# A change to a kernel

A Trainium2 kernel in raw Bass. Each change is traced through the code before it is run; then its result is given, and at the end why.

## The inputs

From the reference program:

~~~python
kernel_name = 'mk_dlrm_tower_d1_rec_r8_e3bb91'
~~~

The reference program's inputs, by name, type and shape:

~~~text
r_bottom_output: float32 [2048, 128]
ids: int32 [2048, 26]
tbl_0: float32 [125000, 128]
tbl_1: float32 [12500, 128]
tbl_2: float32 [12500, 128]
tbl_3: float32 [1000, 128]
tbl_4: float32 [1000, 128]
tbl_5: float32 [12500, 128]
tbl_6: float32 [1250, 128]
tbl_7: float32 [12500, 128]
tbl_8: float32 [12500, 128]
tbl_9: float32 [1000, 128]
tbl_10: float32 [1250, 128]
tbl_11: float32 [12500, 128]
tbl_12: float32 [12500, 128]
tbl_13: float32 [1000, 128]
tbl_14: float32 [1000, 128]
tbl_15: float32 [12500, 128]
tbl_16: float32 [1250, 128]
tbl_17: float32 [1000, 128]
tbl_18: float32 [1250, 128]
tbl_19: float32 [12500, 128]
tbl_20: float32 [1000, 128]
tbl_21: float32 [1000, 128]
tbl_22: float32 [1000, 128]
tbl_23: float32 [1000, 128]
tbl_24: float32 [1000, 128]
tbl_25: float32 [1000, 128]
W_top1: float32 [479, 512]
b_top1: float32 [512]
W_top2: float32 [512, 256]
b_top2: float32 [256]
W_top3: float32 [256, 1]
~~~

## The kernel

This version passes the check below.

~~~python
from contextlib import ExitStack
import concourse.bass as bass
from concourse import mybir
P = 128
D = 128
BATCH = 2048
TABLES = 26
SLOTS = TABLES + 1
BLOCK_TILES = 4
BLOCKS = BATCH // (P * BLOCK_TILES)
TILES = BLOCKS * BLOCK_TILES
BLOCK = P * BLOCK_TILES
HIDDEN1, HIDDEN2 = 512, 256
M1, M2 = HIDDEN1 // P, HIDDEN2 // P
ONEHOT = [3, 4, 9, 13, 14, 17, 20, 21]
ONEHOT_ROWS = 1000
CHUNKS = 8
ACT_CHUNK = 5
ROW_PARTS = ONEHOT_ROWS // CHUNKS
NH = len(ONEHOT)
GATHERED = [f for f in range(TABLES) if f not in ONEHOT]
NG = len(GATHERED)
SLOT_TABLES = GATHERED + ONEHOT
EXTRA = 4
EXTRA_TILES = 3
EXTRA_SAMPLES = P * EXTRA_TILES
FIRST_ONEHOT = ONEHOT + GATHERED[NG - EXTRA:]
GROUP = 4
GROUPS = -(-NG // GROUP)
SIZES = [min(GROUP, NG - GROUP * g) for g in range(GROUPS)]
BLOCK_GROUPS = BLOCK_TILES * GROUPS
LEFT = NG - EXTRA
FIRST_SIZES = [GROUP] * (GROUPS - 2) + [LEFT - GROUP * (GROUPS - 2) - 1, 1]
assert all(0 < n <= m for n, m in zip(FIRST_SIZES, SIZES))
RING = 2
QUADRANT = 32
GRAM = SLOTS - 1
TABLE_RING = 4
TABLES_AHEAD = TABLE_RING - 1
COLUMNS_FROM = [15, 19, 23, 11]
PAIR_TILES = 4
COLUMN_ROWS = [c + PAIR_TILES - 1 for c in COLUMNS_FROM]
ASIDE = 10
ASIDE_MOVES = [(7, 4, 10), (3, 4, 6), (1, 2, 2)]
FREE_ROW = QUADRANT * 3 + COLUMN_ROWS[3]
assert FREE_ROW + sum(n for _, _, n in ASIDE_MOVES) == P
K1 = PAIR_TILES + 1
F32 = mybir.dt.float32
F32R = mybir.dt.float32r
I32 = mybir.dt.int32
ALU = mybir.AluOpType
ACT = mybir.ActivationFunctionType
def dlrm_tower(nc, xT, ids, onehot_ids, row_numbers, gathered, onehot_tables, w1, b1, w2, b2, w3, out):
    with ExitStack() as ctx:
        def sb(name, shape, dt=F32):
            return ctx.enter_context(nc.sbuf_tensor(name, shape, dt))
        def psum(name, shape):
            return ctx.enter_context(nc.psum_tensor(name, shape, F32))
        def sem(name):
            return ctx.enter_context(nc.semaphore(name))
        identity = sb("identity", [P, P])
        index = [sb(f"index{h}", [P, 2 * NG], I32) for h in range(2)]
        rows = sb("rows", [P, RING, NG, D])
        features = sb("features", [P, BLOCK_TILES, P, SLOTS])
        bottom = sb("bottom", [P, BLOCK])
        bottom_hi = sb("bottom_hi", [P, BLOCK], F32R)
        bottom_lo = sb("bottom_lo", [P, BLOCK], F32R)
        row_number = sb("row_number", [P, CHUNKS + 2])
        distance = sb("distance", [P, BLOCK])
        table_raw = sb("table_raw", [P, 2, CHUNKS, D])
        table_hi = sb("table_hi", [P, TABLE_RING, CHUNKS, D], F32R)
        table_lo = sb("table_lo", [P, TABLE_RING, CHUNKS, D], F32R)
        wanted = sb("wanted", [P, 2, BLOCK], I32)
        pairs = sb("pairs", [P, 2, PAIR_TILES, P])
        aside = sb("aside", [P, 2, ASIDE, P])
        pairs_hi = sb("pairs_hi", [P, PAIR_TILES, BLOCK], F32R)
        pairs_lo = sb("pairs_lo", [P, PAIR_TILES, BLOCK], F32R)
        w1_hi = sb("w1_hi", [P, K1, HIDDEN1], F32R)
        w1_lo = sb("w1_lo", [P, K1, HIDDEN1], F32R)
        w2_hi = sb("w2_hi", [P, M1, HIDDEN2], F32R)
        w2_lo = sb("w2_lo", [P, M1, HIDDEN2], F32R)
        b1_sb = sb("b1_sb", [P, M1])
        b2_sb = sb("b2_sb", [P, M2])
        w3_sb = sb("w3_sb", [P, M2])
        h1 = sb("h1", [P, 2, BLOCK])
        y_sb = sb("y_sb", [1, BLOCK])
        onehot = sb("onehot", [P, CHUNKS, BLOCK], F32R)
        h1_hi = onehot[:, 0:M1]
        h1_lo = onehot[:, M1:2 * M1]
        h2 = aside[:, 1].rearrange("p c n -> p (c n)")[:, 0:M2 * BLOCK].rearrange("p (m n) -> p m n", m=M2)
        w1_raw = aside[:].rearrange("p r c n -> p (r c n)").rearrange("p (k n) -> p k n", k=K1)
        w2_raw = h1[:].rearrange("p r n -> p (r n)").rearrange("p (k n) -> p k n", k=M1)
        turned = psum("turned", [P, 2, GROUP, P])
        gram = psum("gram", [P, 2, P // 4, QUADRANT])
        acc = psum("acc", [P, 2, BLOCK])
        index_landed = [sem(f"index_landed{h}") for h in range(2)]
        rows_landed = [[sem(f"rows_landed{r}_{g}") for g in range(GROUPS)] for r in range(RING)]
        bottom_landed = sem("bottom_landed")
        raw_landed = [sem(f"raw_landed{r}") for r in range(2)]
        wanted_landed = [sem(f"wanted_landed{r}") for r in range(2)]
        w1_landed = sem("w1_landed")
        w2_landed = sem("w2_landed")
        small_landed = sem("small_landed")
        row_number_landed = sem("row_number_landed")
        aside_landed = [sem(f"aside_landed{r}") for r in range(2)]
        out_landed = sem("out_landed")
        identity_zero = sem("identity_zero")
        identity_ready = sem("identity_ready")
        transposed = sem("transposed")
        grammed = sem("grammed")
        onehot_used = sem("onehot_used")
        accumulated = sem("accumulated")
        turned_out = sem("turned_out")
        act_regrouped = sem("act_regrouped")
        acc_out = sem("acc_out")
        table_high = sem("table_high")
        distance_ready = sem("distance_ready")
        act_chunk_ready = sem("act_chunk_ready")
        weights_high = sem("weights_high")
        dve_regrouped = sem("dve_regrouped")
        table_split = sem("table_split")
        onehot_ready = sem("onehot_ready")
        weights_split = sem("weights_split")
        cleared = sem("cleared")
        slot0_ready = sem("slot0_ready")
        bottom_high = sem("bottom_high")
        bottom_split = sem("bottom_split")
        pairs_high = sem("pairs_high")
        pairs_split = sem("pairs_split")
        h1_high = sem("h1_high")
        h1_split = sem("h1_split")
        gate = {name: sem(f"gate_{name}") for name in ("sp", "pool", "act")}
        PRIME_TRANSPOSED = RING * GROUPS
        PRIME_TURNED = 2
        PRIME_GRAMMED = BLOCK_TILES
        PRIME_REGROUPED = 2
        PRIME_PAIRS = 2
        PRIME_H1 = 2
        PRIME_OUT = 16
        MLP_FILLS = M1 + M2 + 1
        ACT_QUADRANTS = (2, 3, 3, 3)
        def fills_before(b):
            return b * (NH + MLP_FILLS) + NH + EXTRA
        def fills_before_round(r):
            return 0 if isinstance(r, int) and r == 0 else fills_before(r - 1)
        def tables_of(r):
            return NH + EXTRA if isinstance(r, int) and r == 0 else NH
        def tables_before(r):
            return 0 if isinstance(r, int) and r == 0 else r * NH + EXTRA
        def landed(r, i):
            half = i % 2
            before = 0 if isinstance(r, int) and r == 0 else r * ((NH + 1 - half) // 2) + (EXTRA + 1 - half) // 2
            return 16 * (before + i // 2 + 1)
        def samples_of(r, i):
            return slice(0, BLOCK if i < NH else EXTRA_SAMPLES)
        def group_of(b, q, g):
            first = isinstance(b, int) and b == 0 and q < EXTRA_TILES
            sizes = FIRST_SIZES if first else SIZES
            return sum(sizes[:g]), sizes[g]
        def rows_count(b, q, g):
            if isinstance(b, int) and b == 0 and q < EXTRA_TILES:
                return 16 * FIRST_SIZES[g] * (q // 2 + 1)
            short = len(range(q % 2, EXTRA_TILES, 2))
            return 16 * (SIZES[g] * (2 * b + q // 2 + 1) - short * (SIZES[g] - FIRST_SIZES[g]))
        def at_least(eng, semaphore, count):
            if not (isinstance(count, int) and count <= 0):
                eng.wait_ge(semaphore, count)
        def gated(eng, name, semaphore, count):
            at_least(eng, semaphore, count)
            if not isinstance(count, int):
                eng.sem_inc(gate[name], 1)
        block = ctx.enter_context(nc.Block())
        @block.sync
        def _(sp):
            def load_raw(r, i):
                at_least(sp, table_split, tables_before(r) + (i - 1 if i >= 2 else 0))
                sp.dma_start(table_raw[0:ROW_PARTS, i % 2], onehot_tables[i].rearrange("(p c) d -> p c d", c=CHUNKS)
                             ).then_inc(raw_landed[i % 2], 16)
            def load_wanted(r, i):
                used = tables_before(r) + (i - 1 if i >= 2 else 0)
                gated(sp, "sp", onehot_ready, used * (CHUNKS - 1))
                gated(sp, "sp", act_chunk_ready, used)
                sp.dma_start(wanted[:, i % 2, :], onehot_ids[i:i + 1, bass.ds(r * BLOCK, BLOCK)].to_broadcast([P, BLOCK])
                             ).then_inc(wanted_landed[i % 2], 16)
            def load_bottom(b):
                gated(sp, "sp", bottom_split, b)
                sp.dma_start(bottom[:], xT[:, bass.ds(b * BLOCK, BLOCK)]).then_inc(bottom_landed, 16)
            def load_index(b, h):
                gated(sp, "sp", transposed, (b - 1) * BLOCK_GROUPS + (2 * h + 2) * GROUPS + PRIME_TRANSPOSED)
                sp.dma_start(index[h][:], ids[bass.ds(b, 1), h].rearrange("o p i -> (o p) i")).then_inc(
                    index_landed[h], 16)
            def move_aside(b, q):
                sp.wait_ge(act_regrouped, b * BLOCK_TILES + q + 1 + PRIME_REGROUPED)
                sp.wait_ge(dve_regrouped, b * BLOCK_TILES + q + 1 + PRIME_REGROUPED)
                row = FREE_ROW
                for c, columns, n in ASIDE_MOVES:
                    sp.dma_start(pairs[row:row + n, q % 2, 0:columns, :],
                                 aside[0:n, q % 2, c - 1:c - 1 + columns, :]).then_inc(aside_landed[q % 2], 16)
                    row += n
            sp.dma_start(index[0][:], ids[0, 0]).then_inc(index_landed[0], 16)
            load_wanted(0, 0)
            sp.dma_start(row_number[:], row_numbers).then_inc(row_number_landed, 16)
            load_raw(0, 1)
            load_wanted(0, 1)
            sp.dma_start(index[1][:], ids[0, 1]).then_inc(index_landed[1], 16)
            load_raw(0, 2)
            load_wanted(0, 2)
            load_raw(0, 3)
            for i in range(3, NH + EXTRA):
                load_wanted(0, i)
                if i == 3:
                    load_raw(0, 4)
                if i + 2 < NH + EXTRA:
                    load_raw(0, i + 2)
                if i == NH - 1:
                    load_bottom(0)
                if i == NH:
                    sp.dma_start(w1_raw, w1).then_inc(w1_landed, 16)
                if i == NH + 1:
                    sp.dma_start(w2_raw, w2).then_inc(w2_landed, 16)
                    for to, of in ((b1_sb, b1), (b2_sb, b2), (w3_sb, w3)):
                        sp.dma_start(to[:], of).then_inc(small_landed, 16)
            with sp.Fori(0, BLOCKS - 1) as b:
                for i in range(2):
                    load_raw(b + 1, i)
                    load_wanted(b + 1, i)
                load_index(b + 1, 0)
                load_bottom(b + 1)
                move_aside(b, 0)
                move_aside(b, 1)
                load_raw(b + 1, 2)
                move_aside(b, 2)
                load_raw(b + 1, 3)
                load_wanted(b + 1, 2)
                move_aside(b, 3)
                load_raw(b + 1, 4)
                load_index(b + 1, 1)
                for i in range(3, NH):
                    load_wanted(b + 1, i)
                    if i + 2 < NH:
                        load_raw(b + 1, i + 2)
            for q in range(BLOCK_TILES):
                move_aside(BLOCKS - 1, q)
            sp.wait_ge(out_landed, 16 * BLOCKS + PRIME_OUT)
        @block.gpsimd
        def _(pool):
            pool.memset(identity[:], 0.0).then_inc(identity_zero, 1)
            pool.wait_ge(identity_zero, 1)
            pool.affine_select(out=identity[:], in_=identity[:], compare_op=ALU.not_equal, fill=1.0,
                               base=0, pattern=[[-1, P]], channel_multiplier=1).then_inc(identity_ready, 1)
            def look_up_tile(b, q):
                if q % 2 == 0:
                    pool.wait_ge(index_landed[q // 2], b * 16 + 16)
                for g in range(GROUPS):
                    if g == 0:
                        gated(pool, "pool", transposed, b * BLOCK_GROUPS + q * GROUPS + 2)
                    if g == 2:
                        gated(pool, "pool", transposed, b * BLOCK_GROUPS + (q + 1) * GROUPS)
                    first, n = group_of(b, q, g)
                    for f in range(first, first + n):
                        at = (q % 2) * NG + f
                        pool.indirect_dma_start(
                            out=rows[:, q % RING, f, :], out_offset=None, in_=gathered[f],
                            in_offset=bass.IndirectOffsetOnAxis(ap=index[q // 2][:, at:at + 1], axis=0),
                        ).then_inc(rows_landed[q % RING][g], 16)
            for q in range(BLOCK_TILES):
                look_up_tile(0, q)
            with pool.Fori(1, BLOCKS) as b:
                for q in range(BLOCK_TILES):
                    look_up_tile(b, q)
        TURN_SAMPLES = 16
        TURN_TABLE = NH - GROUPS - 1
        TURN_STEPS = (1, 3)
        FIRST_TURNS = {2 + n: (n // GROUPS, n % GROUPS) for n in range(2 * GROUPS)}
        TURNS = {TURN_TABLE + g: (BLOCK_TILES, g) for g in range(GROUPS)}
        @block.tensor
        def _(pe):
            pe.sem_inc(transposed, PRIME_TRANSPOSED)
            pe.sem_inc(grammed, PRIME_GRAMMED)
            def transpose_group(b, q, g):
                n = q * GROUPS + g
                pe.wait_ge(rows_landed[q % RING][g], rows_count(b, q, g))
                pe.wait_ge(turned_out, b * BLOCK_GROUPS + n - 1 + PRIME_TURNED)
                first, size = group_of(b, q, g)
                for i in range(size):
                    last = pe.transpose(turned[:, n % 2, i, :], rows[:, q % RING, first + i, :], identity[:])
                last.then_inc(transposed, 1)
            def onehot_lookups(r):
                for i in range(tables_of(r)):
                    base = fills_before_round(r)
                    at_least(pe, acc_out, base if i == 0 else base + i - 1)
                    at_least(pe, table_split, tables_before(r) + i + 1)
                    samples = samples_of(r, i)
                    for c in range(CHUNKS):
                        if c != ACT_CHUNK:
                            pe.wait_ge(onehot_ready, (tables_before(r) + i) * (CHUNKS - 1) + c
                                       + (1 if c < ACT_CHUNK else 0))
                        else:
                            pe.wait_ge(act_chunk_ready, tables_before(r) + i + 1)
                        to, of = acc[:, i % 2, samples], onehot[0:ROW_PARTS, c, samples]
                        pe.matmul(to, table_hi[0:ROW_PARTS, i % TABLE_RING, c, :], of, start=(c == 0), stop=False)
                        last = pe.matmul(to, table_lo[0:ROW_PARTS, i % TABLE_RING, c, :], of,
                                         start=False, stop=(c == CHUNKS - 1))
                        if c < CHUNKS - 1:
                            last.then_inc(onehot_used, 1)
                        if c == CHUNKS // 2:
                            if isinstance(r, int):
                                if i in FIRST_TURNS:
                                    transpose_group(0, *FIRST_TURNS[i])
                            elif i in TURNS:
                                transpose_group(r - 1, *TURNS[i])
                    last.then_inc(accumulated, 1)
            def gram_tile(b, q, turn=None):
                pe.wait_ge(turned_out, b * BLOCK_GROUPS + (q + 1) * GROUPS + PRIME_TURNED)
                pe.wait_ge(act_regrouped, b * BLOCK_TILES + q - 1 + PRIME_REGROUPED)
                pe.wait_ge(dve_regrouped, b * BLOCK_TILES + q - 1 + PRIME_REGROUPED)
                for i in range(P):
                    at = QUADRANT * (i % 4)
                    last = pe.matmul(gram[at:at + GRAM, q % 2, i // 4, 0:GRAM],
                                     features[:, q, i, 0:GRAM], features[:, q, i, 1:SLOTS], start=True, stop=True)
                    if turn and (i + 1) % TURN_SAMPLES == 0 and (i + 1) // TURN_SAMPLES <= GROUPS:
                        turn((i + 1) // TURN_SAMPLES - 1)
                last.then_inc(grammed, 1)
            def product(to, w_hi, w_lo, x_hi, x_lo, first, last):
                pe.matmul(to, w_hi, x_hi, start=first, stop=False)
                pe.matmul(to, w_hi, x_lo, start=False, stop=False)
                return pe.matmul(to, w_lo, x_hi, start=False, stop=last)
            def mlp(b, fill, base, turn=None):
                pe.wait_ge(bottom_split, b + 1)
                for m in range(M1):
                    pe.wait_ge(acc_out, base + max(fill - 1, 0))
                    to = acc[:, fill % 2, :]
                    at = slice(m * P, (m + 1) * P)
                    for step, k in enumerate((PAIR_TILES, *range(PAIR_TILES))):
                        if k == 0 and m == 0:
                            pe.wait_ge(pairs_split, b * BLOCK_TILES + BLOCK_TILES + PRIME_PAIRS)
                        x_hi, x_lo = ((bottom_hi[:, :], bottom_lo[:, :]) if k == PAIR_TILES
                                      else (pairs_hi[:, k, :], pairs_lo[:, k, :]))
                        last = product(to, w1_hi[:, k, at], w1_lo[:, k, at], x_hi, x_lo,
                                       k == PAIR_TILES, k == PAIR_TILES - 1)
                        if turn and step in TURN_STEPS and m * len(TURN_STEPS) + TURN_STEPS.index(step) < GROUPS:
                            turn(m * len(TURN_STEPS) + TURN_STEPS.index(step))
                    last.then_inc(accumulated, 1)
                    fill += 1
                pe.wait_ge(acc_out, base + fill)
                at = [slice(m * P, (m + 1) * P) for m in range(M2)]
                for k, m in [(k, m) for ks in (range(M1 - 1), (M1 - 1,)) for m in range(M2) for k in ks]:
                    if m == 0:
                        pe.wait_ge(h1_split, b * M1 + k + 1 + PRIME_H1)
                    last = product(acc[:, (fill + m) % 2, :], w2_hi[:, k, at[m]], w2_lo[:, k, at[m]],
                                   h1_hi[:, k, :], h1_lo[:, k, :], k == 0, k == M1 - 1)
                    if k == M1 - 1:
                        last.then_inc(accumulated, 1)
                fill += M2
            def output_layer(fill, base):
                pe.wait_ge(acc_out, base + fill)
                for k in range(M2):
                    last = pe.matmul(acc[0:1, fill % 2, :], w3_sb[:, k:k + 1], h2[:, k, :],
                                     start=(k == 0), stop=(k == M2 - 1))
                last.then_inc(accumulated, 1)
            def first_gram(b, after_group1=None):
                def between(g):
                    transpose_group(b, 2, g)
                    if g == 1 and after_group1:
                        after_group1()
                pe.wait_ge(slot0_ready, b + 1)
                gram_tile(b, 0, between)
            def block_steps(b, more):
                gram_tile(b, 1, lambda g: transpose_group(b, 3, g))
                gram_tile(b, 2)
                gram_tile(b, 3)
                if more:
                    onehot_lookups(b + 1)
                    mlp(b, NH, fills_before(b), lambda g: transpose_group(b, BLOCK_TILES + 1, g))
                    first_gram(b + 1, lambda: output_layer(NH + MLP_FILLS - 1, fills_before(b)))
                else:
                    mlp(b, 0, fills_before(b))
                    output_layer(MLP_FILLS - 1, fills_before(b))
            pe.wait_ge(identity_ready, 1)
            onehot_lookups(0)
            pe.wait_ge(acc_out, NH + EXTRA)
            first_gram(0)
            pe.wait_ge(cleared, 1)
            pe.wait_ge(weights_split, 2)
            with pe.Fori(0, BLOCKS - 1) as b:
                block_steps(b, True)
            block_steps(BLOCKS - 1, False)
        def regroup(copy, q, quadrants):
            for s in quadrants:
                def of(n, c, columns):
                    return gram[QUADRANT * s:QUADRANT * s + n, q % 2, :, c - 1:c - 1 + columns].rearrange(
                        "f t k -> f k t")
                def to(t, start, n, columns):
                    return t[start:start + n, q % 2, 0:columns, :].rearrange("f k (t s) -> f s k t", s=4)[:, s]
                copy(to(aside, 0, ASIDE, ASIDE), of(ASIDE, 1, ASIDE))
                for j in range(4):
                    last = copy(to(pairs, QUADRANT * j, COLUMN_ROWS[j], PAIR_TILES),
                                of(COLUMN_ROWS[j], COLUMNS_FROM[j], PAIR_TILES))
            return last
        @block.scalar
        def _(act):
            act.sem_inc(turned_out, PRIME_TURNED)
            act.sem_inc(act_regrouped, PRIME_REGROUPED)
            act.sem_inc(out_landed, PRIME_OUT)
            def turned_group(b, q, g):
                if g == 0:
                    act.wait_ge(grammed, b * BLOCK_TILES + q + 1 - BLOCK_TILES + PRIME_GRAMMED)
                n = q * GROUPS + g
                act.wait_ge(transposed, b * BLOCK_GROUPS + n + 1 + PRIME_TRANSPOSED)
                first, size = group_of(b, q, g)
                nc.scalar.copy(
                    features[:, q % BLOCK_TILES, :, 1 + first:1 + first + size].rearrange("d b f -> d f b"),
                    turned[:, n % 2, 0:size, :]).then_inc(turned_out, 1)
            def turned_tile(b, q):
                for g in range(GROUPS):
                    turned_group(b, q, g)
            def regroup_tile(b, q):
                act.wait_ge(grammed, b * BLOCK_TILES + q + 1 + PRIME_GRAMMED)
                act.wait_ge(pairs_split, b * BLOCK_TILES + q - 1 + PRIME_PAIRS)
                regroup(nc.scalar.copy, q, range(ACT_QUADRANTS[q])).then_inc(act_regrouped, 1)
            def table_high_part(r, i):
                act.wait_ge(raw_landed[i % 2], landed(r, i))
                if i >= TABLE_RING:
                    act.wait_ge(accumulated, fills_before_round(r) + i + 1 - TABLE_RING)
                nc.scalar.copy(table_hi[0:ROW_PARTS, i % TABLE_RING], table_raw[0:ROW_PARTS, i % 2]).then_inc(
                    table_high, 1)
            def act_chunk(r, i):
                act.wait_ge(wanted_landed[i % 2], landed(r, i))
                samples = samples_of(r, i)
                at_least(act, act_chunk_ready, tables_before(r) + i)
                nc.scalar.activation(distance[0:ROW_PARTS, samples], wanted[0:ROW_PARTS, i % 2, samples], ACT.Abs,
                                     bias=row_number[0:ROW_PARTS, CHUNKS:CHUNKS + 1]).then_inc(distance_ready, 1)
                act.wait_ge(distance_ready, tables_before(r) + i + 1)
                if i >= 1:
                    act.wait_ge(onehot_used, (tables_before(r) + i - 1) * (CHUNKS - 1) + ACT_CHUNK + 1)
                nc.scalar.activation(onehot[0:ROW_PARTS, ACT_CHUNK, samples], distance[0:ROW_PARTS, samples], ACT.Relu,
                                     scale=-1.0, bias=row_number[0:ROW_PARTS, CHUNKS + 1:CHUNKS + 2]).then_inc(
                                         act_chunk_ready, 1)
            def onehot_out(r):
                for i in range(tables_of(r)):
                    if isinstance(r, int):
                        if i in FIRST_TURNS:
                            turned_group(0, *FIRST_TURNS[i])
                    elif i in TURNS:
                        turned_group(r - 1, *TURNS[i])
                    if i + 1 < tables_of(r):
                        act_chunk(r, i + 1)
                    act.wait_ge(accumulated, fills_before_round(r) + i + 1)
                    slot = 1 + (NG + i if i < NH else NG - EXTRA + i - NH)
                    samples = samples_of(r, i)
                    nc.scalar.copy(features[:, 0:samples.stop // P, :, slot].rearrange("d q b -> d (q b)"),
                                   acc[:, i % 2, samples]).then_inc(acc_out, 1)
                    if i + TABLES_AHEAD < tables_of(r):
                        table_high_part(r, i + TABLES_AHEAD)
            def mlp_out(b, fill, base, turned_of=None):
                for m in range(M1):
                    if turned_of:
                        for g in range(m * len(TURN_STEPS), min((m + 1) * len(TURN_STEPS), GROUPS)):
                            turned_of(g)
                    act.wait_ge(accumulated, base + fill + 1)
                    act.wait_ge(h1_split, b * M1 + m - 1 + PRIME_H1)
                    nc.scalar.activation(h1[:, m % 2, :], acc[:, fill % 2, :], ACT.Relu,
                                         bias=b1_sb[:, m:m + 1]).then_inc(acc_out, 1)
                    fill += 1
                for m in range(M2):
                    act.wait_ge(accumulated, base + fill + 1)
                    nc.scalar.activation(h2[:, m, :], acc[:, fill % 2, :], ACT.Relu,
                                         bias=b2_sb[:, m:m + 1]).then_inc(acc_out, 1)
                    fill += 1
            def output(b, fill, base):
                act.wait_ge(accumulated, base + fill + 1)
                act.wait_ge(out_landed, 16 * b + PRIME_OUT)
                nc.scalar.copy(y_sb[:], acc[0:1, fill % 2, :]).then_inc(acc_out, 1)
                gated(act, "act", acc_out, base + fill + 1)
                act.dma_start(out[:, bass.ds(b * BLOCK, BLOCK)], y_sb[:]).then_inc(out_landed, 16)
            def block_steps(b, more):
                for q in range(BLOCK_TILES):
                    regroup_tile(b, q)
                    if q == 0:
                        turned_tile(b, 3)
                    if more:
                        if q == 1:
                            act_chunk(b + 1, 0)
                        if q < TABLES_AHEAD:
                            table_high_part(b + 1, q)
                if more:
                    onehot_out(b + 1)
                    mlp_out(b, NH, fills_before(b), lambda g: turned_group(b, BLOCK_TILES + 1, g))
                    for g in range(GROUPS):
                        turned_group(b + 1, 2, g)
                        if g == 1:
                            output(b, NH + MLP_FILLS - 1, fills_before(b))
                else:
                    mlp_out(b, 0, fills_before(b))
                    output(b, MLP_FILLS - 1, fills_before(b))
            act.dma_start(table_raw[0:ROW_PARTS, 0], onehot_tables[0].rearrange("(p c) d -> p c d", c=CHUNKS)
                          ).then_inc(raw_landed[0], 16)
            table_high_part(0, 0)
            act.wait_ge(row_number_landed, 16)
            act_chunk(0, 0)
            for i in range(1, TABLES_AHEAD):
                table_high_part(0, i)
            onehot_out(0)
            act.wait_ge(w1_landed, 16)
            nc.scalar.copy(w1_hi[:], w1_raw).then_inc(weights_high, 1)
            act.wait_ge(w2_landed, 16)
            nc.scalar.copy(w2_hi[:], w2_raw).then_inc(weights_high, 1)
            turned_tile(0, 2)
            act.wait_ge(small_landed, 3 * 16)
            act.wait_ge(cleared, 1)
            act.wait_ge(weights_split, 2)
            with act.Fori(0, BLOCKS - 1) as b:
                block_steps(b, True)
            block_steps(BLOCKS - 1, False)
        @block.vector
        def _(dve):
            dve.sem_inc(dve_regrouped, PRIME_REGROUPED)
            dve.sem_inc(pairs_split, PRIME_PAIRS)
            dve.sem_inc(h1_split, PRIME_H1)
            def table_low_part(r, i):
                dve.wait_ge(table_high, tables_before(r) + i + 1)
                dve.tensor_tensor(table_lo[0:ROW_PARTS, i % TABLE_RING], table_raw[0:ROW_PARTS, i % 2],
                                  table_hi[0:ROW_PARTS, i % TABLE_RING], ALU.subtract).then_inc(table_split, 1)
            def onehot_chunk(r, i, c):
                if c == ACT_CHUNK:
                    return
                if c == 0:
                    dve.wait_ge(wanted_landed[i % 2], landed(r, i))
                if i >= 1:
                    if c < CHUNKS - 1:
                        dve.wait_ge(onehot_used, (tables_before(r) + i - 1) * (CHUNKS - 1) + c + 1)
                    else:
                        dve.wait_ge(accumulated, fills_before_round(r) + i)
                samples = samples_of(r, i)
                dve.tensor_scalar(onehot[0:ROW_PARTS, c, samples], wanted[0:ROW_PARTS, i % 2, samples],
                                  row_number[0:ROW_PARTS, c:c + 1], None, ALU.is_equal).then_inc(onehot_ready, 1)
            def onehots(r, i):
                for c in range(CHUNKS):
                    onehot_chunk(r, i, c)
                if TABLES_AHEAD <= i + 2 < tables_of(r):
                    table_low_part(r, i + 2)
            def fill_slot0(b):
                dve.wait_ge(bottom_landed, 16 * (b + 1))
                dve.tensor_copy(features[:, :, :, 0].rearrange("d q b -> d (q b)"), bottom[:]).then_inc(slot0_ready, 1)
            def split_bottom(b):
                dve.tensor_copy(bottom_hi[:], bottom[:]).then_inc(bottom_high, 1)
                dve.wait_ge(bottom_high, b + 1)
                dve.tensor_tensor(bottom_lo[:], bottom[:], bottom_hi[:], ALU.subtract).then_inc(bottom_split, 1)
            def regroup_tile(b, q):
                dve.wait_ge(grammed, b * BLOCK_TILES + q + 1 + PRIME_GRAMMED)
                dve.wait_ge(pairs_split, b * BLOCK_TILES + q - 1 + PRIME_PAIRS)
                regroup(dve.tensor_copy, q, range(ACT_QUADRANTS[q], 4)).then_inc(dve_regrouped, 1)
            def split_tile(b, q):
                dve.wait_ge(act_regrouped, b * BLOCK_TILES + q + 1 + PRIME_REGROUPED)
                dve.wait_ge(dve_regrouped, b * BLOCK_TILES + q + 1 + PRIME_REGROUPED)
                dve.wait_ge(aside_landed[q % 2], 16 * len(ASIDE_MOVES) * (2 * b + q // 2 + 1))
                at = slice(q * P, (q + 1) * P)
                dve.tensor_copy(pairs_hi[:, :, at], pairs[:, q % 2]).then_inc(pairs_high, 1)
                dve.wait_ge(pairs_high, b * BLOCK_TILES + q + 1)
                dve.tensor_tensor(pairs_lo[:, :, at], pairs[:, q % 2], pairs_hi[:, :, at],
                                  ALU.subtract).then_inc(pairs_split, 1)
            def split_h1(b, base):
                for m in range(M1):
                    dve.wait_ge(acc_out, base + m + 1)
                    dve.tensor_copy(h1_hi[:, m, :], h1[:, m % 2, :]).then_inc(h1_high, 1)
                    dve.wait_ge(h1_high, b * M1 + m + 1)
                    dve.tensor_tensor(h1_lo[:, m, :], h1[:, m % 2, :], h1_hi[:, m, :],
                                      ALU.subtract).then_inc(h1_split, 1)
            def block_steps(b, more):
                for q in range(BLOCK_TILES):
                    regroup_tile(b, q)
                    if more:
                        for c in range(3 * q, min(3 * q + 3, CHUNKS)):
                            onehot_chunk(b + 1, 0, c)
                    if 0 < q < 3:
                        split_tile(b, q - 1)
                    if more and q in LOW_PARTS:
                        for i in LOW_PARTS[q]:
                            table_low_part(b + 1, i)
                if more:
                    for c in range(CHUNKS):
                        onehot_chunk(b + 1, 1, c)
                    for i in range(2, TABLES_AHEAD + 1):
                        table_low_part(b + 1, i)
                    for i in range(2, NH):
                        onehots(b + 1, i)
                        if i in SPLIT_AFTER:
                            split_tile(b, SPLIT_AFTER[i])
                    split_h1(b, fills_before(b) + NH)
                    fill_slot0(b + 1)
                    split_bottom(b + 1)
                else:
                    split_tile(b, 2)
                    split_tile(b, 3)
                    split_h1(b, fills_before(b))
            LOW_PARTS = {1: (0,), 2: (1,)}
            SPLIT_AFTER = {2: 2, 4: 3}
            dve.memset(pairs[:], 0.0).then_inc(cleared, 1)
            dve.wait_ge(row_number_landed, 16)
            onehots(0, 0)
            for i in range(TABLES_AHEAD):
                table_low_part(0, i)
                if i == 1:
                    for c in range(CHUNKS):
                        onehot_chunk(0, 1, c)
            table_low_part(0, TABLES_AHEAD)
            for i in range(2, NH + EXTRA):
                onehots(0, i)
            fill_slot0(0)
            split_bottom(0)
            dve.wait_ge(weights_high, 2)
            dve.tensor_tensor(w1_lo[:], w1_raw, w1_hi[:], ALU.subtract).then_inc(weights_split, 1)
            dve.tensor_tensor(w2_lo[:], w2_raw, w2_hi[:], ALU.subtract).then_inc(weights_split, 1)
            dve.wait_ge(weights_split, 2)
            dve.wait_ge(cleared, 1)
            with dve.Fori(0, BLOCKS - 1) as b:
                block_steps(b, True)
            block_steps(BLOCKS - 1, False)
def layer1_rows():
    import numpy as np
    feature = [0] + [1 + t for t in SLOT_TABLES]
    number = {}
    for f in range(SLOTS):
        for g in range(f + 1, SLOTS):
            number[f, g] = number[g, f] = len(number) // 2
    at = np.full((P, PAIR_TILES), -1)
    for k in range(PAIR_TILES):
        for j in range(4):
            g = COLUMNS_FROM[j] + k
            for f in range(g):
                at[QUADRANT * j + f, k] = number[feature[f], feature[g]]
        row = FREE_ROW
        for c, columns, n in ASIDE_MOVES:
            if k < columns:
                for f in range(c + k):
                    at[row + f, k] = number[feature[f], feature[c + k]]
            row += n
    return at, len(number) // 2
def kernel(**inputs):
    import numpy as np
    import concourse.bacc as bacc
    from concourse.bass_utils import run_bass_kernel_spmd
    a = {name: np.asarray(v) for name, v in inputs.items()}
    at, pairs = layer1_rows()
    w1 = np.zeros((P, K1, HIDDEN1), np.float32)
    w1[:, :PAIR_TILES][at >= 0] = a["W_top1"][at[at >= 0]]
    w1[:, PAIR_TILES] = a["W_top1"][pairs:]
    row_numbers = np.arange(P * CHUNKS, dtype=np.float32).reshape(P, CHUNKS)
    row_numbers = np.concatenate([row_numbers, -row_numbers[:, ACT_CHUNK:ACT_CHUNK + 1], np.ones((P, 1), np.float32)], axis=1)
    arrays = {
        "in_xT": a["r_bottom_output"].T,
        "in_ids": a["ids"][:, GATHERED].reshape(BLOCKS, 2, 2, P, NG).transpose(0, 1, 3, 2, 4).reshape(BLOCKS, 2, P, 2 * NG),
        "in_onehot_ids": a["ids"][:, FIRST_ONEHOT].T,
        "in_row_numbers": row_numbers,
        "in_w1": w1,
        "in_b1": a["b_top1"].reshape(M1, P).T,
        "in_w2": a["W_top2"].reshape(M1, P, HIDDEN2).transpose(1, 0, 2),
        "in_b2": a["b_top2"].reshape(M2, P).T,
        "in_w3": a["W_top3"].reshape(M2, P).T,
    }
    for f in range(TABLES):
        arrays[f"in_tbl_{f}"] = a[f"tbl_{f}"]
    arrays = {name: np.ascontiguousarray(x) for name, x in arrays.items()}
    nc = bacc.Bacc("TRN2", target_bir_lowering=False, num_devices=1)
    ap = {name: nc.dram_tensor(name, x.shape, mybir.dt.from_np(x.dtype), kind="ExternalInput").ap()
          for name, x in arrays.items()}
    out = nc.dram_tensor("out", (BATCH, 1), F32, kind="ExternalOutput").ap()
    dlrm_tower(nc, ap["in_xT"], ap["in_ids"], ap["in_onehot_ids"], ap["in_row_numbers"],
               [ap[f"in_tbl_{f}"] for f in GATHERED], [ap[f"in_tbl_{f}"] for f in FIRST_ONEHOT],
               ap["in_w1"], ap["in_b1"], ap["in_w2"], ap["in_b2"], ap["in_w3"],
               out.rearrange("n o -> o n"))
    r = run_bass_kernel_spmd(nc, [arrays], core_ids=[0])
    return r.results[0]["out"]
~~~

## The check

Each version is built for the chip and then run in the instruction-level simulator with its race detector on. The run must end, and the outputs must be finite and agree with the reference within bounds. A version can fail by a data race, a semaphore race, a deadlock, NaN or inf, wrong values, a read of memory that it has not written, or a refusal by the build. The simulator fills memory that was never written with NaN and refuses most reads of bytes that still belong to an earlier tile. The race detector takes semaphore waits and drains, with what follows from them, as order. Queue order serves between TensorE's matmuls and transposes, except in the row-tile case below; on another engine it does not order a compute instruction's write after an earlier compute instruction's read, whatever the distance. It also counts as data races, when nothing orders them, two engines on one PSUM bank and 32-partition quadrant, reads included; two matmuls from different row tiles of one tiling mode into one bank and quadrant; and two Pool instructions in which different Q7 cores both read or both write the same 16 partitions, the cores being counted from each operand's start partition. A wait on an engine's compute instruction covers its earlier compute instructions. Most reads of SBUF or PSUM bytes last written under another tensor's name are refused, padding included.

## Change 1, to the kernel above

~~~diff
--- before.py
+++ after.py
@@ -21,7 +21,7 @@
 GATHERED = [f for f in range(TABLES) if f not in ONEHOT]
 NG = len(GATHERED)
 SLOT_TABLES = GATHERED + ONEHOT
-EXTRA = 4
+EXTRA = 3
 EXTRA_TILES = 3
 EXTRA_SAMPLES = P * EXTRA_TILES
 FIRST_ONEHOT = ONEHOT + GATHERED[NG - EXTRA:]
~~~

### Trace

1. The diff has one hunk: `EXTRA = 4` becomes 3. It feeds `FIRST_ONEHOT`, `LEFT`, `FIRST_SIZES`, `tables_of(0)`, `tables_before`, `fills_before`, `landed`, the slot formula in `onehot_out`, and every round-0 loop over `NH + EXTRA`. Buffers touched include `rows`, `features`, `table_raw`, `wanted`, `table_hi`/`table_lo`, `acc`, `turned`. Semaphores touched include `rows_landed`, `raw_landed`, `wanted_landed`, `acc_out`, `accumulated`, `transposed`, `turned_out`.

2. Derived constants: NG = 18, GROUPS = 5, SIZES = [4,4,4,4,2], LEFT = 15. FIRST_SIZES = [4,4,4] + [15-12-1, 1] = [4,4,4,2,1]. The assert holds, since 2 <= 4 and 1 <= 2. The sum is 15. The extra tables take slots 1 + 15 + (0,1,2) = 16, 17, 18, and the one-hot tables begin at slot 19. Every feature slot still has a planned writer.

3. Does an odd EXTRA break the two-deep landing rings? Round 0 has tables 0..10: six even, five odd. `landed(1, 0)` gives before = 4 + 4//2 = 6, so 112. `landed(1, 1)` gives 4 + 3//2 = 5, so 96. Both match the DMAs issued. Table 10 and round 1's table 0 now share buffer 0 back to back. `load_raw(1, 0)` waits `table_split` >= 11, and `load_wanted` waits `onehot_ready` >= 77 and `act_chunk_ready` >= 11. Those cover all previous readers, so this closes.

4. `acc` ring: the first wait of round 1 is `acc_out` >= `fills_before(0)` = 11, which is every fill of round 0. The slot parity may repeat safely. `table_hi` for round 1's tables 0..2 follows `regroup_tile`, whose `grammed` wait comes after all round-0 matmuls in TensorE's in-order stream. No fault there.

5. `rows_count`: tile 0 group 3 wants 32, tile 2 group 3 wants 64. Tile 3 group 3 wants 16*(4*2 - 1*(4-2)) = 96, equal to 2 + 4 DMAs. The counts agree with Pool's issues.

6. SP round 0: the loop i = 3..10 issues `load_raw` up to 10, bottom at i = 7, w1 at 8, w2 and the small operands at 9. All are still issued.

7. Now the turns inside round 0. `FIRST_TURNS = {2 + n: (n // GROUPS, n % GROUPS) for n in range(2 * GROUPS)}` has keys 2..11 and does not depend on EXTRA. PE's loop is `for i in range(tables_of(r))`, now i = 0..10. Key 11, which is (tile 1, group 4), is never visited. At i = 2 the turn is n = 0; at i = 6 it is n = 4; at i = 10 it is n = 8. ACT's `onehot_out(0)` loops over the same range and also omits `turned_group(0, 1, 4)`. Is that omitted group made up elsewhere? `first_gram` turns tile 2, `gram_tile(b, 1, ...)` turns tile 3, and `TURNS` starts at BLOCK_TILES. Nothing does n = 9.

8. Counts after round 0: `transposed` = 10 prime + 9 = 19, and `turned_out` = 2 + 9 = 11. `pe.wait_ge(acc_out, NH + EXTRA)` wants 11 and gets it. `gram_tile(0, 0)` wants `turned_out` >= 5 + 2 = 7, satisfied, and `slot0_ready` arrives from DVE.

9. At i = 15 of that gram tile, `transpose_group(0, 2, 0)` has n = 10. It waits `rows_landed[0][0]` >= 128. Pool's tile 2 needed `transposed` >= 12 and later 15, both met. It also waits `turned_out` >= 10 - 1 + 2 = 11, exactly met. It runs and `transposed` becomes 20.

10. ACT meanwhile reaches `turned_tile(0, 2)` after the weight copies. Group 0 waits `grammed` >= 3 (prime 4, met), then `transposed` >= 0 + 10 + 1 + 10 = 21. The value is 20, so ACT stops.

11. PE goes on to i = 31 and calls `transpose_group(0, 2, 1)`, n = 11. Its wait is `turned_out` >= 12, with 11 present. Only ACT's copy increments it, and ACT waits on PE's next transpose. Could another engine raise either? `transposed` is incremented only in PE, and `turned_out` only in ACT. Pool's tile 3 waits, 17 and 20, are met, then its loop wants 22. DVE waits for `grammed` >= 5. None breaks the cycle.

12. Anything earlier? Tile 3's gathers after `transposed` >= 20 overwrite tile 1 rows that nobody reads any more. PSUM `turned` slot 0, last filled by n = 8, was copied out before n = 10 wrote it, by the wait of 11. The missing feature slot of tile 1 would matter only in `gram_tile(0, 1)`, which is never reached.

13. Weighing: the ring parities and landing counts hold, but the dropped turn leaves the counters one short, and PE and ACT wait on each other on every schedule. The unwritten feature column comes later and is masked. The forecast is a deadlock in the first gram tile.

Verdict before the run: it deadlocks (chance of passing: 2 in 100).

### Result

The version deadlocked.

~~~text
DeadlockException: Deadlock detected!
simulate(): machine quiescent with 45 timeline(s) still parked — deadlock:
  core 0 I-1160: parked on SemWait { wait: SyncWait { sync_type: semaphore, id: 130, ant_name: Some("turned_out"), wait_mode: sem_ge_imm, wait_value: Some(12), wait_reg: None }, receive_overhead_ns: 29 }
  core 0 I-163: parked on SemWait { wait: SyncWait { sync_type: semaphore, id: 131, ant_name: Some("act_regrouped"), wait_mode: sem_ge_reg, wait_value: None, wait_reg: Some("SP_tmp_160") }, receive_overhead_ns: 0 }
  core 0 I-3196: parked on SemWait { wait: SyncWait { sync_type: semaphore, id: 126, ant_name: Some("transposed"), wait_mode: sem_ge_imm, wait_value: Some(21), wait_reg: None }, receive_overhead_ns: 8 }
[cut]
~~~

## Trying a fix

Steps 7 to 11 found this: key 11 of `FIRST_TURNS` lies outside the 11 tables. I-1160 wants `turned_out` 12 with 11 present, and I-3196 wants `transposed` 21 with 20 present. Tying the first key to `NH + EXTRA` supplies the missing turn to PE and ACT alike.

~~~diff
--- before.py
+++ after.py
@@ -272,5 +272,5 @@
         TURN_TABLE = NH - GROUPS - 1
         TURN_STEPS = (1, 3)
-        FIRST_TURNS = {2 + n: (n // GROUPS, n % GROUPS) for n in range(2 * GROUPS)}
+        FIRST_TURNS = {NH + EXTRA - 2 * GROUPS + n: (n // GROUPS, n % GROUPS) for n in range(2 * GROUPS)}
         TURNS = {TURN_TABLE + g: (BLOCK_TILES, g) for g in range(GROUPS)}
         @block.tensor
~~~

The keys become 1 to 10, so all ten turns run and round 0 ends with `transposed` 20 and `turned_out` 12. The new risk is the turn at table 1: PE needs only `turned_out` 1 and the first rows, and ACT has already issued chunk 5 of table 1. The landing counts and rings for an odd `EXTRA` also close, so a second fault looks unlikely. Chance of passing: 93 in 100.

The patched version passed the check.

The run confirms that all ten turns of round 0 are performed with `EXTRA = 3`, and that no second fault in the check lay behind the deadlock; the patched version was not run on a chip. The patch cures the fault: it adds no wait and keeps the change, only starting the turns at table 1. Another place to mend is after both round-0 loops, where PE and ACT could each perform the leftover turn.

## Why change 1 failed

The deciding rule is in the code: the absolute counts assume that all ten turns of round 0 take place. Before the change, `EXTRA = 4` gave twelve tables, and the last key of `FIRST_TURNS` was the last table, so every turn was visited. A chip would hang too, since the Trainium skill's page on debugging hangs lists unsatisfiable semaphore waits as a cause.

The trace in hindsight. The forecast was right. Step 7 decided it, and steps 8 to 11 followed the counts to the two waits that the message prints.

Step 2 is false in "Every feature slot still has a planned writer": tile 1's group 4 is feature 14, slot 15, and its turn is skipped, so that slot has none in tile 1. Step 12 names the missing slot. The patched version does not have this hole, because there the last key is 10, which the loop visits.

The first run stopped inside the first gram tile's turns and did not test the round-1 parity counts of steps 3 and 4. The patched version ran past them with `EXTRA = 3` and passed, which agrees with both steps.

To carry over. When a constant shortens a loop that also carries other work keyed by iteration number, check that every key still falls inside the loop, and recount the absolute semaphore waits that assume all of that work.
